# A change to a kernel

A Trainium2 kernel in Tile for eight cores. Each change is traced through the code before it is run; then its result is given, and at the end why.

## The reference

~~~python
import numpy as np
import jax
import jax.numpy as jnp
def _softmax(x, axis=-1):
    return jax.nn.softmax(x, axis=axis)
def _gelu(x):
    return jax.nn.gelu(x, approximate=True)
def _silu(x):
    return jax.nn.silu(x)
def _sigmoid(x):
    return jax.nn.sigmoid(x)
def _layernorm(x, axis=-1, eps=1e-5):
    m = jnp.mean(x, axis=axis, keepdims=True)
    v = jnp.var(x, axis=axis, keepdims=True)
    return (x - m) / jnp.sqrt(v + eps)
def _scatter_add(tgt, idx, src, axis=0):
    return tgt.at[idx].add(src)
def _segment_sum(src, seg, n):
    return jax.ops.segment_sum(src, seg, n)
kernel_name = 'mk_adj_preln_d1_adj_512_c73bf2'
def setup_float32(seed: int = 0):
    np.random.seed(seed)
    _w = jnp.asarray
    def _rec_inputs():
        import jax
        import jax.numpy as jnp
        _gk = jax.random.key(0)
        x = -0.0002928 + 1 * jax.random.normal(jax.random.fold_in(_gk, 1), (16, 1024, 512), jnp.float32)
        _w = (1.0 + jnp.arange(1024, dtype=jnp.float32)) ** -0.5
        _w = _w / _w.mean()
        _pij = jnp.clip(0.0078125 * _w[:, None] * _w[None, :], 0.0, 1.0)
        _a = jax.random.uniform(jax.random.fold_in(_gk, 2), (1024, 1024)) < _pij
        _a = jnp.logical_or(_a, jnp.eye(1024, dtype=bool))
        _af = _a.astype(jnp.float32)
        adj = _af
        return x, adj
    x, adj = _rec_inputs()
    def _L0_gnn_setup():
        import jax, jax.numpy as jnp
        import numpy as np
        B, N, D = (4, 2048, 512)
        H, HD = (8, 64)
        key = jax.random.key(0)
        ks = jax.random.split(key, 6)
        x = jax.random.normal(ks[0], (B, N, D), dtype=jnp.float32)
        adj = (jax.random.uniform(ks[1], (N, N)) < 0.1).astype(jnp.float32)
        adj = jnp.maximum(adj, jnp.eye(N, dtype=jnp.float32))
        s = 0.02
        Wq = jax.random.normal(ks[2], (D, H * HD), dtype=jnp.float32) * s
        Wk = jax.random.normal(ks[3], (D, H * HD), dtype=jnp.float32) * s
        Wv = jax.random.normal(ks[4], (D, H * HD), dtype=jnp.float32) * s
        bq = jnp.zeros((H * HD,), dtype=jnp.float32)
        bk = jnp.zeros((H * HD,), dtype=jnp.float32)
        bv = jnp.zeros((H * HD,), dtype=jnp.float32)
        return {'x': x, 'adj': adj, 'Wq': Wq, 'bq': bq, 'Wk': Wk, 'bk': bk, 'Wv': Wv, 'bv': bv}
    _L0_gnn_all = _L0_gnn_setup()
    _L0_gnn_in = {k: v for k, v in _L0_gnn_all.items() if k in ('Wq', 'bq', 'Wk', 'bk', 'Wv', 'bv', )}
    del _L0_gnn_all
    return {
        "x": x,
        "adj": adj,
        "L0_gnn_Wq": _L0_gnn_in["Wq"],
        "L0_gnn_bq": _L0_gnn_in["bq"],
        "L0_gnn_Wk": _L0_gnn_in["Wk"],
        "L0_gnn_bk": _L0_gnn_in["bk"],
        "L0_gnn_Wv": _L0_gnn_in["Wv"],
        "L0_gnn_bv": _L0_gnn_in["bv"],
    }
def reference_float32(x, adj, L0_gnn_Wq, L0_gnn_bq, L0_gnn_Wk, L0_gnn_bk, L0_gnn_Wv, L0_gnn_bv):
    import jax
    import jax.numpy as jnp
    def _L0_gnn_ref(x, adj, Wq, bq, Wk, bk, Wv, bv):
        import jax, jax.numpy as jnp
        import numpy as np
        B, N, D = (4, 2048, 512)
        H, HD = (8, 64)
        b, n, _ = x.shape
        q = (x @ Wq + bq).reshape(b, n, H, HD)
        k = (x @ Wk + bk).reshape(b, n, H, HD)
        v = (x @ Wv + bv).reshape(b, n, H, HD)
        scores = jnp.einsum('bihd,bjhd->bhij', q, k) / jnp.sqrt(jnp.float32(HD))
        mask = jnp.where(adj == 0, jnp.float32(-1000000000.0), jnp.float32(0.0))
        scores = scores + mask[None, None, :, :]
        weights = jax.nn.softmax(scores, axis=-1)
        out = jnp.einsum('bhij,bjhd->bihd', weights, v)
        return out.reshape(b, n, H * HD)
    h = jnp.maximum(_layernorm(x, axis=-1), 0.0)
    x = x + _L0_gnn_ref(h, adj, L0_gnn_Wq, L0_gnn_bq, L0_gnn_Wk, L0_gnn_bk, L0_gnn_Wv, L0_gnn_bv)
    return x
_drawn_inputs = setup_float32
def setup_float32(seed=0):
    import zlib
    import numpy as np
    out = dict(_drawn_inputs(seed))
    spreads = {'L0_gnn_bq': (0.0, 0.8), 'L0_gnn_bk': (0.0, 0.8), 'L0_gnn_bv': (0.0, 0.1)}
    factors = {'L0_gnn_Wq': 7.476, 'L0_gnn_Wk': 6.99}
    for name, (base, spread) in spreads.items():
        noise = np.random.default_rng([zlib.crc32(name.encode()), seed]).standard_normal(out[name].shape)
        drawn = base * np.exp(spread * noise) if base else spread * noise
        out[name] = jnp.asarray(drawn.astype(out[name].dtype))
    for name, factor in factors.items():
        out[name] = (out[name] * factor).astype(out[name].dtype)
    return out
def setup_inputs():
    return {k: jnp.asarray(v).astype(jnp.bfloat16) for k, v in setup_float32(0).items()}
def reference(**inputs):
    out = reference_float32(**{k: v.astype(jnp.float32) for k, v in inputs.items()})
    return jax.tree.map(lambda v: v.astype(jnp.bfloat16), out)
~~~

## The kernel

This version passes the check below.

~~~python
import concourse.bass as bass
import concourse.tile as tile
from concourse import mybir
from concourse.masks import make_identity
from concourse.libnrt import PhysicalAddress, get_dma_mask_from_physical, logical_to_physical_core_id
ACT = mybir.ActivationFunctionType
ALU = mybir.AluOpType
BF = mybir.dt.bfloat16
F32 = mybir.dt.float32
ET = mybir.EngineType
def input_shard_spec():
    return {}
def kernel(tc, ins, outs):
    nc = tc.nc
    x, adj = ins["x"], ins["adj"]
    wq, wk, wv = ins["L0_gnn_Wq"], ins["L0_gnn_Wk"], ins["L0_gnn_Wv"]
    bq, bk, bv = ins["L0_gnn_bq"], ins["L0_gnn_bk"], ins["L0_gnn_bv"]
    out = outs[0]
    with (
        tc.sbuf_pool(name="const", bufs=1) as cp,
        tc.sbuf_pool(name="work", bufs=1) as wp,
        tc.psum_pool(name="ps", bufs=1) as pp,
    ):
        xs = cp.tile([128, 16, 512], BF, name="xs")
        pid = nc.partition_id()
        xv = x.rearrange("b (t p) d -> p (b t) d", p=128)[:, bass.ds(pid * 16, 16), :]
        wq_s = cp.tile([128, 4, 512], BF, name="wq_s")
        wk_s = cp.tile([128, 4, 512], BF, name="wk_s")
        wv_s = cp.tile([128, 4, 512], BF, name="wv_s")
        adj_s = cp.tile([128, 8, 1024], BF, name="adj_s")
        bqk = cp.tile([128, 2, 4], BF, name="bqk")
        bv_s = cp.tile([128, 512], BF, name="bv_s")
        for t in range(4):
            nc.sync.dma_start(out=xs[:, t, :], in_=xv[:, t, :])
        nc.scalar.dma_start(out=wq_s[:], in_=wq.rearrange("(k p) n -> p k n", p=128))
        nc.scalar.dma_start(out=wk_s[:], in_=wk.rearrange("(k p) n -> p k n", p=128))
        for t in range(4, 8):
            nc.sync.dma_start(out=xs[:, t, :], in_=xv[:, t, :])
        with nc.allow_non_contiguous_dma("bias"):
            nc.gpsimd.dma_start(out=bqk[:, 0, :], in_=bq.rearrange("(h p) -> p h", p=128))
            nc.gpsimd.dma_start(out=bqk[:, 1, :], in_=bk.rearrange("(h p) -> p h", p=128))
        nc.gpsimd.dma_start(out=bv_s[:], in_=bv.rearrange("(o n) -> o n", o=1).broadcast_to([128, 512]))
        adj_v = adj.rearrange("(t p) k -> p t k", p=128)
        for t in range(4):
            nc.sync.dma_start(out=adj_s[:, 2 * t : 2 * t + 2, :], in_=adj_v[:, 2 * t : 2 * t + 2, :])
        nc.sync.dma_start(out=wv_s[:], in_=wv.rearrange("(k p) n -> p k n", p=128))
        for t in range(8, 16, 2):
            nc.sync.dma_start(out=xs[:, t : t + 2, :], in_=xv[:, t : t + 2, :])
        ident = cp.tile([128, 128], BF, name="ident")
        make_identity(nc, ident[:])
        neghalf = cp.tile([128, 4], F32, name="neghalf")
        nc.gpsimd.memset(neghalf[:], -0.5)
        bqk32 = cp.tile([128, 2, 4], F32, name="bqk32")
        nc.gpsimd.tensor_copy(bqk32[:], bqk[:])
        hT = [cp.tile([128, 4, 1024], BF, name=f"hT{b}") for b in range(2)]
        QT = [cp.tile([128, 4, 1024], BF, name=f"QT{b}") for b in range(2)]
        KT = [cp.tile([128, 4, 1024], BF, name=f"KT{b}") for b in range(2)]
        V = [cp.tile([128, 8, 8, 65], BF, name=f"V{b}") for b in range(2)]
        maskT = cp.tile([128, 8, 1024], BF, name="maskT")
        rec_all = cp.tile([128, 16, 2, 4], F32, name="rec_all")
        for b in range(2):
            nc.gpsimd.memset(V[b][:, :, :, 64:65], 1.0)
        mv = cp.tile([128, 16, 2], F32, name="mv")
        rstd = cp.tile([128, 16], F32, name="rstd")
        def ln_stats(t0, n):
            for t in range(t0, t0 + n):
                st = wp.tile([128, 6], F32, name="st", bufs=4)
                nc.vector.bn_stats(out=st[:], in_=xs[:, t, :])
                nc.vector.bn_aggr(out=mv[:, t, :], in_=st[:])
            nc.gpsimd.tensor_scalar(
                out=rstd[:, t0 : t0 + n], in0=mv[:, t0 : t0 + n, 1], scalar1=1e-5, scalar2=1.0, op0=ALU.add, op1=ALU.mult
            )
            nc.gpsimd.tensor_tensor(
                out=rstd[:, t0 : t0 + n], in0=rstd[:, t0 : t0 + n], in1=neghalf[:, :n], op=ALU.pow
            )
        def ln_tile(t, use_s=False):
            b, tt = divmod(t, 8)
            hn = wp.tile([128, 512], BF, name="hn", bufs=3)
            nc.vector.tensor_scalar(
                out=hn[:], in0=xs[:, t, :], scalar1=mv[:, t, 0:1], scalar2=rstd[:, t : t + 1],
                op0=ALU.subtract, op1=ALU.mult,
            )
            if use_s:
                ps = pp.tile([128, 4, 128], BF, name="tps", tag="S", bufs=3)
            else:
                ps = pp.tile([128, 4, 128], BF, name="tps", tag="F", bufs=1)
            for d in range(4):
                nc.tensor.transpose(ps[:, d, :], hn[:, d * 128 : (d + 1) * 128], ident[:])
            nc.scalar.activation(hT[b][:, :, tt * 128 : (tt + 1) * 128], ps[:], ACT.Relu)
        def adj_tile(k):
            ps = pp.tile([128, 8, 128], BF, name="tps", tag="S", bufs=3)
            for q in range(8):
                nc.tensor.transpose(ps[:, q, :], adj_s[:, q, k * 128 : (k + 1) * 128], ident[:])
            nc.vector.tensor_scalar(
                out=maskT[:, k, :], in0=ps[:].rearrange("p a b -> p (a b)"), scalar1=0.0, scalar2=None, op0=ALU.not_equal
            )
        flip = [0]
        def f_qk(b, which, hp, half):
            w, dst = (wq_s, QT[b]) if which == 0 else (wk_s, KT[b])
            ps = pp.tile([128, 512], F32, name="fps", tag="F", bufs=1)
            for d in range(4):
                nc.tensor.matmul(
                    ps[:], lhsT=w[:, d, hp * 128 : (hp + 1) * 128], rhs=hT[b][:, d, half * 512 : (half + 1) * 512],
                    start=(d == 0), stop=(d == 3),
                )
            dsl = dst[:, hp, half * 512 : (half + 1) * 512]
            flip[0] ^= 1
            if flip[0]:
                nc.scalar.activation(dsl, ps[:], ACT.Identity, bias=bqk32[:, which, hp : hp + 1])
            else:
                nc.vector.tensor_scalar(
                    out=dsl, in0=ps[:], scalar1=bqk32[:, which, hp : hp + 1], scalar2=None, op0=ALU.add
                )
        def f_v(b, kt):
            ps = pp.tile([128, 512], F32, name="fps", tag="F", bufs=1)
            for d in range(4):
                nc.tensor.matmul(
                    ps[:], lhsT=hT[b][:, d, kt * 128 : (kt + 1) * 128], rhs=wv_s[:, d, :],
                    start=(d == 0), stop=(d == 3),
                )
            nc.vector.tensor_tensor(
                out=V[b][:, kt, :, 0:64], in0=ps[:].rearrange("p (h d) -> p h d", h=8),
                in1=bv_s[:].rearrange("p (h d) -> p h d", h=8), op=ALU.add,
            )
        units = [(b, qh, hp) for b in range(2) for qh in range(2) for hp in range(4)]
        fill = {}
        def add(g, fn, *a):
            fill.setdefault(g, []).append((fn, a))
        for g, fs in enumerate([[0, 1], [2], [3], [4], [5, 6, 7]]):
            for k in fs:
                add(g, f_v, 0, k)
        add(1, f_qk, 0, 0, 1, 0)
        add(2, f_qk, 0, 1, 1, 0)
        add(3, f_qk, 0, 1, 1, 1)
        add(5, f_qk, 0, 0, 2, 0)
        add(6, f_qk, 0, 1, 2, 0)
        add(7, f_qk, 0, 1, 2, 1)
        add(8, f_qk, 0, 0, 3, 0)
        add(9, f_qk, 0, 1, 3, 0)
        add(10, f_qk, 0, 1, 3, 1)
        for hp in range(4):
            add(11 + 4 * hp, f_qk, 0, 0, hp, 1)
        for i, t in enumerate(range(8, 16)):
            add(12 + i + i // 3, ln_tile, t)
        add(24, f_qk, 1, 0, 0, 0)
        add(25, f_qk, 1, 1, 0, 0)
        add(26, f_qk, 1, 1, 0, 1)
        for k in range(4):
            add(27 + k, f_v, 1, k)
        for k in range(4, 8):
            add(27 + k, f_v, 1, k)
        add(32, f_qk, 1, 0, 1, 0)
        add(33, f_qk, 1, 1, 1, 0)
        add(35, f_qk, 1, 1, 1, 1)
        for hp in (2, 3):
            g0 = 36 + 4 * (hp - 2)
            add(g0, f_qk, 1, 0, hp, 0)
            add(g0 + 1, f_qk, 1, 1, hp, 0)
            add(g0 + 2, f_qk, 1, 1, hp, 1)
        for hp in range(4):
            add(44 + 4 * hp, f_qk, 1, 0, hp, 1)
        P = {}
        stage = {}
        tmps = {}
        def s_step(g):
            u, i = divmod(g, 4)
            b, qh, hp = units[u]
            Pt = wp.tile([128, 2, 2, 512], BF, name="P", bufs=9)
            P[(u, i)] = Pt
            for r in range(2):
                kt = 2 * i + r
                ps = pp.tile([128, 2, 512], F32, name="sps", tag="S", bufs=3)
                for j in range(2):
                    nc.tensor.matmul(
                        ps[:, j, :],
                        lhsT=KT[b][64 * j : 64 * j + 64, hp, kt * 128 : (kt + 1) * 128],
                        rhs=QT[b][64 * j : 64 * j + 64, hp, qh * 512 : (qh + 1) * 512],
                        start=True, stop=True,
                    )
                nc.scalar.activation(Pt[:, r, :, :], ps[:], ACT.Exp, scale=0.125)
        def mask_step(g):
            u, i = divmod(g, 4)
            b, qh, hp = units[u]
            Pt = P[(u, i)]
            m = maskT[:, 2 * i : 2 * i + 2, qh * 512 : (qh + 1) * 512]
            mb = m.unsqueeze(2).broadcast_to([128, 2, 2, 512])
            nc.vector.tensor_tensor(out=Pt[:], in0=Pt[:], in1=mb, op=ALU.mult)
        pvt = {}
        def pv_step(g):
            u, i = divmod(g, 4)
            b, qh, hp = units[u]
            j, half = divmod(i, 2)
            if half == 0:
                pvt[u] = pp.tile([128, 4, 65], F32, name="pv", tag="PV", bufs=1)
            pv = pvt[u]
            for kt in range(4 * half, 4 * half + 4):
                Pt = P[(u, kt // 2)]
                for qt in range(4):
                    nc.tensor.matmul(
                        pv[:, qt, :], lhsT=Pt[:, kt % 2, j, qt * 128 : (qt + 1) * 128],
                        rhs=V[b][:, kt, 2 * hp + j, :],
                        start=(kt == 0 and qt == 0), stop=(kt == 7 and qt == 3), skip_group_check=True,
                    )
        def epi_step(g):
            u, i = divmod(g, 4)
            b, qh, hp = units[u]
            j, half = divmod(i, 2)
            if half == 0:
                return
            pv = pvt[u]
            c, hpp = divmod(u, 2)
            if hpp == 0 and j == 0:
                stage[c] = wp.tile([128, 4, 256], BF, name="stg", bufs=2)
            if j == 0:
                tmps[u] = wp.tile([128, 4, 128], BF, name="tmp", bufs=2)
            tmp = tmps[u]
            rec = rec_all[:, u, j, :]
            nc.vector.reciprocal(out=rec, in_=pv[:, :, 64])
            nc.vector.tensor_tensor(
                out=tmp[:, :, 64 * j : 64 * j + 64], in0=pv[:, :, 0:64], in1=rec.unsqueeze(2).broadcast_to([128, 4, 64]), op=ALU.mult
            )
            if j == 1:
                t0 = b * 8 + qh * 4
                nc.vector.tensor_tensor(
                    out=stage[c][:, :, 128 * hpp : 128 * hpp + 128], in0=tmp[:],
                    in1=xs[:, t0 : t0 + 4, hp * 128 : (hp + 1) * 128], op=ALU.add,
                )
                if hpp == 1:
                    send(c)
        outv = out.rearrange("(r b) (t p) d -> p r b t d", b=2, p=128)
        def engines8(ps, pd):
            mask = get_dma_mask_from_physical(ps, pd)
            picked = [e for e in range(16) if mask >> e & 1][-8:]
            return sum(1 << e for e in picked)
        def send(c):
            b, qh, hp = units[2 * c]
            rows = slice(qh * 4, qh * 4 + 4)
            cols = slice(hp * 128, hp * 128 + 256)
            for arm in tc.SwitchCoreId([ET.Pool, ET.SP]):
                rank = arm.logical % 8
                if rank == 0:
                    if c == 0:
                        cc.wait_entry_barrier(synchronizes=[land])
                    nc.sync.dma_start(out=outv[:, 0, b, rows, cols], in_=stage[c][:])
                    cc.wait_inc(cc.sems[c], 56, acquire=[land[c]])
                    for r in range(1, 8):
                        nc.sync.dma_start(
                            out=outv[:, r, b, rows, cols], in_=land[c, r].rearrange("p (t d) -> p t d", t=4)
                        )
                else:
                    dst = logical_to_physical_core_id(arm.logical - rank, arm.node_id_4, trn_type="TRN2")
                    pa = PhysicalAddress.from_phys(dst, node_id=arm.node_id_4)
                    cc.remote_dma(
                        land[c, rank], stage[c][:].rearrange("p t d -> p (t d)"), remote_sem=cc.sems[c],
                        pid=pa.pnc, routing_id=pa.rid, dma_engine_mask=engines8(arm.pa.phys, dst),
                    )
        ln_stats(0, 4)
        for t in range(4):
            ln_tile(t, True)
        f_qk(0, 0, 0, 0)
        f_qk(0, 1, 0, 0)
        ln_stats(4, 4)
        for t in range(4, 8):
            ln_tile(t, True)
        f_qk(0, 1, 0, 1)
        for k in range(8):
            adj_tile(k)
        G = 64
        land = nc.dram_tensor("land", [8, 8, 128, 1024], BF, kind="Internal")[:]
        ctx = tc.collective(replica_groups=[list(range(8))], shared_outs=[land], sems=8)
        cc = ctx.__enter__()
        for g in range(G + 4):
            if g < G:
                s_step(g)
            if g >= 4:
                pv_step(g - 4)
            if g == 8:
                ln_stats(8, 4)
            if g == 10:
                ln_stats(12, 4)
            for fn, a in fill.get(g, []):
                fn(*a)
            if g >= 4:
                epi_step(g - 4)
            if g < G:
                mask_step(g)
        ctx.__exit__(None, None, None)
~~~

## The check

Each version is built for the chip and then run in the instruction-level simulator with its race detector on. The run must end, and the outputs must be finite and agree with the reference within bounds. A version can fail by a data race, a semaphore race, a deadlock, NaN or inf, wrong values, a read of memory that it has not written, or a refusal by the build. The simulator fills memory that was never written with NaN and refuses most reads of bytes that still belong to an earlier tile. Tile gives a tile its slot at its first write; tiles of one tag take their slots in the order in which the code first writes them, while other ready work may be reordered; a deadlock over slots is found when the kernel is built.

## Change 1, to the kernel above

~~~diff
--- before.py
+++ after.py
@@ -16,52 +16,73 @@
     wq, wk, wv = ins["L0_gnn_Wq"], ins["L0_gnn_Wk"], ins["L0_gnn_Wv"]
     bq, bk, bv = ins["L0_gnn_bq"], ins["L0_gnn_bk"], ins["L0_gnn_bv"]
     out = outs[0]
+    units = [(b, qh, hp) for b in range(2) for hp in range(4) for qh in range(2)]
+    pieces = [
+        (3, 0, range(0, 8), 0, 256),
+        (7, 0, range(0, 8), 256, 256),
+        (11, 1, range(0, 8), 0, 256),
+        (12, 1, range(0, 4), 256, 128),
+        (13, 1, range(4, 8), 256, 128),
+        (14, 1, range(0, 4), 384, 128),
+        (15, 1, range(4, 8), 384, 128),
+    ]
+    npieces = len(pieces)
+    place, opens = {}, set()
+    for u, (b, qh, hp) in enumerate(units):
+        for c, (last, pb, ts, c0, cn) in enumerate(pieces):
+            if pb == b and qh * 4 in ts and c0 <= hp * 128 < c0 + cn:
+                if c not in [p[0] for p in place.values()]:
+                    opens.add(u)
+                r0 = qh * 4 - ts[0]
+                place[u] = (c, slice(r0, r0 + 4), slice(hp * 128 - c0, hp * 128 - c0 + 128))
     with (
         tc.sbuf_pool(name="const", bufs=1) as cp,
         tc.sbuf_pool(name="work", bufs=1) as wp,
         tc.psum_pool(name="ps", bufs=1) as pp,
     ):
+        lands = [
+            nc.dram_tensor(f"land{c}", [8, 128, len(ts) * cn], BF, kind="Internal")[:]
+            for c, (_, _, ts, _, cn) in enumerate(pieces)
+        ]
         xs = cp.tile([128, 16, 512], BF, name="xs")
-        pid = nc.partition_id()
-        xv = x.rearrange("b (t p) d -> p (b t) d", p=128)[:, bass.ds(pid * 16, 16), :]
         wq_s = cp.tile([128, 4, 512], BF, name="wq_s")
         wk_s = cp.tile([128, 4, 512], BF, name="wk_s")
         wv_s = cp.tile([128, 4, 512], BF, name="wv_s")
-        adj_s = cp.tile([128, 8, 1024], BF, name="adj_s")
         bqk = cp.tile([128, 2, 4], BF, name="bqk")
         bv_s = cp.tile([128, 512], BF, name="bv_s")
-        for t in range(4):
-            nc.sync.dma_start(out=xs[:, t, :], in_=xv[:, t, :])
-        nc.scalar.dma_start(out=wq_s[:], in_=wq.rearrange("(k p) n -> p k n", p=128))
-        nc.scalar.dma_start(out=wk_s[:], in_=wk.rearrange("(k p) n -> p k n", p=128))
-        for t in range(4, 8):
-            nc.sync.dma_start(out=xs[:, t, :], in_=xv[:, t, :])
-        with nc.allow_non_contiguous_dma("bias"):
-            nc.gpsimd.dma_start(out=bqk[:, 0, :], in_=bq.rearrange("(h p) -> p h", p=128))
-            nc.gpsimd.dma_start(out=bqk[:, 1, :], in_=bk.rearrange("(h p) -> p h", p=128))
-        nc.gpsimd.dma_start(out=bv_s[:], in_=bv.rearrange("(o n) -> o n", o=1).broadcast_to([128, 512]))
-        adj_v = adj.rearrange("(t p) k -> p t k", p=128)
-        for t in range(4):
-            nc.sync.dma_start(out=adj_s[:, 2 * t : 2 * t + 2, :], in_=adj_v[:, 2 * t : 2 * t + 2, :])
-        nc.sync.dma_start(out=wv_s[:], in_=wv.rearrange("(k p) n -> p k n", p=128))
-        for t in range(8, 16, 2):
-            nc.sync.dma_start(out=xs[:, t : t + 2, :], in_=xv[:, t : t + 2, :])
         ident = cp.tile([128, 128], BF, name="ident")
-        make_identity(nc, ident[:])
         neghalf = cp.tile([128, 4], F32, name="neghalf")
-        nc.gpsimd.memset(neghalf[:], -0.5)
         bqk32 = cp.tile([128, 2, 4], F32, name="bqk32")
-        nc.gpsimd.tensor_copy(bqk32[:], bqk[:])
-        hT = [cp.tile([128, 4, 1024], BF, name=f"hT{b}") for b in range(2)]
+        hT = [cp.tile([128, 8, 4, 128], BF, name=f"hT{b}") for b in range(2)]
+        hn1 = cp.tile([128, 8, 512], BF, name="hn1")
         QT = [cp.tile([128, 4, 1024], BF, name=f"QT{b}") for b in range(2)]
         KT = [cp.tile([128, 4, 1024], BF, name=f"KT{b}") for b in range(2)]
         V = [cp.tile([128, 8, 8, 65], BF, name=f"V{b}") for b in range(2)]
         maskT = cp.tile([128, 8, 1024], BF, name="maskT")
         rec_all = cp.tile([128, 16, 2, 4], F32, name="rec_all")
-        for b in range(2):
-            nc.gpsimd.memset(V[b][:, :, :, 64:65], 1.0)
         mv = cp.tile([128, 16, 2], F32, name="mv")
         rstd = cp.tile([128, 16], F32, name="rstd")
+        pid = nc.sync.partition_id()
+        xv = x.rearrange("b (t p) d -> p (b t) d", p=128)[:, bass.ds(pid * 16, 16), :]
+        wqv = wq.rearrange("(k p) n -> p k n", p=128)
+        nc.scalar.dma_start(out=wq_s[:, 0:2, :], in_=wqv[:, 0:2, :])
+        for t in range(4):
+            nc.sync.dma_start(out=xs[:, t, :], in_=xv[:, t, :])
+        nc.scalar.dma_start(out=wq_s[:, 2:4, :], in_=wqv[:, 2:4, :])
+        nc.sync.dma_start(out=wk_s[:], in_=wk.rearrange("(k p) n -> p k n", p=128))
+        nc.sync.dma_start(out=xs[:, 4:6, :], in_=xv[:, 4:6, :])
+        nc.sync.dma_start(out=xs[:, 6:8, :], in_=xv[:, 6:8, :])
+        nc.sync.dma_start_transpose(out=maskT[:, :, 0:512], in_=adj[0:512, :])
+        nc.sync.dma_start(out=wv_s[:], in_=wv.rearrange("(k p) n -> p k n", p=128))
+        nc.sync.dma_start_transpose(out=maskT[:, :, 512:1024], in_=adj[512:1024, :])
+        for t in range(8, 16, 4):
+            nc.sync.dma_start(out=xs[:, t : t + 4, :], in_=xv[:, t : t + 4, :])
+        nc.gpsimd.memset(neghalf[:], -0.5)
+        make_identity(nc, ident[:])
+        with nc.allow_non_contiguous_dma("bias"):
+            nc.gpsimd.dma_start(out=bqk[:, 0, :], in_=bq.rearrange("(h p) -> p h", p=128))
+            nc.gpsimd.dma_start(out=bqk[:, 1, :], in_=bk.rearrange("(h p) -> p h", p=128))
+        nc.gpsimd.dma_start(out=bv_s[:], in_=bv.rearrange("(o n) -> o n", o=1).broadcast_to([128, 512]))
         def ln_stats(t0, n):
             for t in range(t0, t0 + n):
                 st = wp.tile([128, 6], F32, name="st", bufs=4)
@@ -73,103 +94,60 @@
             nc.gpsimd.tensor_tensor(
                 out=rstd[:, t0 : t0 + n], in0=rstd[:, t0 : t0 + n], in1=neghalf[:, :n], op=ALU.pow
             )
-        def ln_tile(t, use_s=False):
-            b, tt = divmod(t, 8)
-            hn = wp.tile([128, 512], BF, name="hn", bufs=3)
+        def psum(tag, shape, dt):
+            return pp.tile(shape, dt, name="f_" + tag, tag=tag, bufs=3 if tag == "S" else 1)
+        def ln_norm(t, hn):
             nc.vector.tensor_scalar(
-                out=hn[:], in0=xs[:, t, :], scalar1=mv[:, t, 0:1], scalar2=rstd[:, t : t + 1],
+                out=hn, in0=xs[:, t, :], scalar1=mv[:, t, 0:1], scalar2=rstd[:, t : t + 1],
                 op0=ALU.subtract, op1=ALU.mult,
             )
-            if use_s:
-                ps = pp.tile([128, 4, 128], BF, name="tps", tag="S", bufs=3)
-            else:
-                ps = pp.tile([128, 4, 128], BF, name="tps", tag="F", bufs=1)
+        def ln_tile(tag, t):
+            hn = wp.tile([128, 512], BF, name="hn", bufs=4)
+            ln_norm(t, hn[:])
+            ps = psum(tag, [128, 4, 128], BF)
             for d in range(4):
                 nc.tensor.transpose(ps[:, d, :], hn[:, d * 128 : (d + 1) * 128], ident[:])
-            nc.scalar.activation(hT[b][:, :, tt * 128 : (tt + 1) * 128], ps[:], ACT.Relu)
-        def adj_tile(k):
-            ps = pp.tile([128, 8, 128], BF, name="tps", tag="S", bufs=3)
-            for q in range(8):
-                nc.tensor.transpose(ps[:, q, :], adj_s[:, q, k * 128 : (k + 1) * 128], ident[:])
-            nc.vector.tensor_scalar(
-                out=maskT[:, k, :], in0=ps[:].rearrange("p a b -> p (a b)"), scalar1=0.0, scalar2=None, op0=ALU.not_equal
-            )
-        flip = [0]
-        def f_qk(b, which, hp, half):
+            nc.scalar.activation(hT[0][:, t, :, :], ps[:], ACT.Relu)
+        def mask_ne(half, k0, n):
+            m = maskT[:, k0 : k0 + n, half * 512 : (half + 1) * 512]
+            nc.vector.tensor_scalar(out=m, in0=m, scalar1=0.0, scalar2=None, op0=ALU.not_equal)
+        def bias_residual(t):
+            nc.gpsimd.tensor_tensor(out=xs[:, t, :], in0=xs[:, t, :], in1=bv_s[:], op=ALU.add)
+        def f_qk(tag, b, which, hp, half, eng=0):
             w, dst = (wq_s, QT[b]) if which == 0 else (wk_s, KT[b])
-            ps = pp.tile([128, 512], F32, name="fps", tag="F", bufs=1)
+            ps = psum(tag, [128, 512], F32)
             for d in range(4):
                 nc.tensor.matmul(
-                    ps[:], lhsT=w[:, d, hp * 128 : (hp + 1) * 128], rhs=hT[b][:, d, half * 512 : (half + 1) * 512],
+                    ps[:], lhsT=w[:, d, hp * 128 : (hp + 1) * 128], rhs=hT[b][:, 4 * half : 4 * half + 4, d, :],
                     start=(d == 0), stop=(d == 3),
                 )
             dsl = dst[:, hp, half * 512 : (half + 1) * 512]
-            flip[0] ^= 1
-            if flip[0]:
+            if eng:
                 nc.scalar.activation(dsl, ps[:], ACT.Identity, bias=bqk32[:, which, hp : hp + 1])
             else:
                 nc.vector.tensor_scalar(
                     out=dsl, in0=ps[:], scalar1=bqk32[:, which, hp : hp + 1], scalar2=None, op0=ALU.add
                 )
-        def f_v(b, kt):
-            ps = pp.tile([128, 512], F32, name="fps", tag="F", bufs=1)
+        def f_v(tag, b, kt, eng=0):
+            ps = psum(tag, [128, 512], F32)
             for d in range(4):
                 nc.tensor.matmul(
-                    ps[:], lhsT=hT[b][:, d, kt * 128 : (kt + 1) * 128], rhs=wv_s[:, d, :],
-                    start=(d == 0), stop=(d == 3),
-                )
-            nc.vector.tensor_tensor(
-                out=V[b][:, kt, :, 0:64], in0=ps[:].rearrange("p (h d) -> p h d", h=8),
-                in1=bv_s[:].rearrange("p (h d) -> p h d", h=8), op=ALU.add,
-            )
-        units = [(b, qh, hp) for b in range(2) for qh in range(2) for hp in range(4)]
-        fill = {}
-        def add(g, fn, *a):
-            fill.setdefault(g, []).append((fn, a))
-        for g, fs in enumerate([[0, 1], [2], [3], [4], [5, 6, 7]]):
-            for k in fs:
-                add(g, f_v, 0, k)
-        add(1, f_qk, 0, 0, 1, 0)
-        add(2, f_qk, 0, 1, 1, 0)
-        add(3, f_qk, 0, 1, 1, 1)
-        add(5, f_qk, 0, 0, 2, 0)
-        add(6, f_qk, 0, 1, 2, 0)
-        add(7, f_qk, 0, 1, 2, 1)
-        add(8, f_qk, 0, 0, 3, 0)
-        add(9, f_qk, 0, 1, 3, 0)
-        add(10, f_qk, 0, 1, 3, 1)
-        for hp in range(4):
-            add(11 + 4 * hp, f_qk, 0, 0, hp, 1)
-        for i, t in enumerate(range(8, 16)):
-            add(12 + i + i // 3, ln_tile, t)
-        add(24, f_qk, 1, 0, 0, 0)
-        add(25, f_qk, 1, 1, 0, 0)
-        add(26, f_qk, 1, 1, 0, 1)
-        for k in range(4):
-            add(27 + k, f_v, 1, k)
-        for k in range(4, 8):
-            add(27 + k, f_v, 1, k)
-        add(32, f_qk, 1, 0, 1, 0)
-        add(33, f_qk, 1, 1, 1, 0)
-        add(35, f_qk, 1, 1, 1, 1)
-        for hp in (2, 3):
-            g0 = 36 + 4 * (hp - 2)
-            add(g0, f_qk, 1, 0, hp, 0)
-            add(g0 + 1, f_qk, 1, 1, hp, 0)
-            add(g0 + 2, f_qk, 1, 1, hp, 1)
-        for hp in range(4):
-            add(44 + 4 * hp, f_qk, 1, 0, hp, 1)
-        P = {}
-        stage = {}
-        tmps = {}
+                    ps[:], lhsT=hT[b][:, kt, d, :], rhs=wv_s[:, d, :], start=(d == 0), stop=(d == 3),
+                )
+            src = ps[:].rearrange("p (h d) -> p h d", h=8)
+            if eng:
+                nc.scalar.activation(V[b][:, kt, :, 0:64], src, ACT.Copy)
+            else:
+                nc.vector.tensor_copy(V[b][:, kt, :, 0:64], src)
+        P, pvt = {}, {}
         def s_step(g):
             u, i = divmod(g, 4)
             b, qh, hp = units[u]
-            Pt = wp.tile([128, 2, 2, 512], BF, name="P", bufs=9)
+            Pt = wp.tile([128, 2, 2, 512], BF, name="P", bufs=11)
             P[(u, i)] = Pt
             for r in range(2):
                 kt = 2 * i + r
-                ps = pp.tile([128, 2, 512], F32, name="sps", tag="S", bufs=3)
+                ps = psum("S", [128, 2, 512], F32)
                 for j in range(2):
                     nc.tensor.matmul(
                         ps[:, j, :],
@@ -178,22 +156,22 @@
                         start=True, stop=True,
                     )
                 nc.scalar.activation(Pt[:, r, :, :], ps[:], ACT.Exp, scale=0.125)
-        def mask_step(g):
+        def mask_step(g, split=False):
             u, i = divmod(g, 4)
             b, qh, hp = units[u]
             Pt = P[(u, i)]
-            m = maskT[:, 2 * i : 2 * i + 2, qh * 512 : (qh + 1) * 512]
-            mb = m.unsqueeze(2).broadcast_to([128, 2, 2, 512])
-            nc.vector.tensor_tensor(out=Pt[:], in0=Pt[:], in1=mb, op=ALU.mult)
-        pvt = {}
-        def pv_step(g):
-            u, i = divmod(g, 4)
+            for r0, n in ((0, 1), (1, 1)) if split else ((0, 2),):
+                m = maskT[:, 2 * i + r0 : 2 * i + r0 + n, qh * 512 : (qh + 1) * 512]
+                nc.vector.tensor_tensor(
+                    out=Pt[:, r0 : r0 + n], in0=Pt[:, r0 : r0 + n],
+                    in1=m.unsqueeze(2).broadcast_to([128, n, 2, 512]), op=ALU.mult,
+                )
+        def pv_mms(u, j, kts, tag):
             b, qh, hp = units[u]
-            j, half = divmod(i, 2)
-            if half == 0:
-                pvt[u] = pp.tile([128, 4, 65], F32, name="pv", tag="PV", bufs=1)
-            pv = pvt[u]
-            for kt in range(4 * half, 4 * half + 4):
+            if 0 in kts:
+                pvt[(u, j)] = psum(tag, [128, 4, 65], F32)
+            pv = pvt[(u, j)]
+            for kt in kts:
                 Pt = P[(u, kt // 2)]
                 for qt in range(4):
                     nc.tensor.matmul(
@@ -201,31 +179,31 @@
                         rhs=V[b][:, kt, 2 * hp + j, :],
                         start=(kt == 0 and qt == 0), stop=(kt == 7 and qt == 3), skip_group_check=True,
                     )
-        def epi_step(g):
-            u, i = divmod(g, 4)
+        tmps, stages = {}, {}
+        def epilogue(u, j):
             b, qh, hp = units[u]
-            j, half = divmod(i, 2)
-            if half == 0:
-                return
-            pv = pvt[u]
-            c, hpp = divmod(u, 2)
-            if hpp == 0 and j == 0:
-                stage[c] = wp.tile([128, 4, 256], BF, name="stg", bufs=2)
+            pv = pvt[(u, j)]
             if j == 0:
                 tmps[u] = wp.tile([128, 4, 128], BF, name="tmp", bufs=2)
             tmp = tmps[u]
             rec = rec_all[:, u, j, :]
             nc.vector.reciprocal(out=rec, in_=pv[:, :, 64])
             nc.vector.tensor_tensor(
-                out=tmp[:, :, 64 * j : 64 * j + 64], in0=pv[:, :, 0:64], in1=rec.unsqueeze(2).broadcast_to([128, 4, 64]), op=ALU.mult
+                out=tmp[:, :, 64 * j : 64 * j + 64], in0=pv[:, :, 0:64],
+                in1=rec.unsqueeze(2).broadcast_to([128, 4, 64]), op=ALU.mult,
             )
             if j == 1:
-                t0 = b * 8 + qh * 4
-                nc.vector.tensor_tensor(
-                    out=stage[c][:, :, 128 * hpp : 128 * hpp + 128], in0=tmp[:],
-                    in1=xs[:, t0 : t0 + 4, hp * 128 : (hp + 1) * 128], op=ALU.add,
-                )
-                if hpp == 1:
+                t0 = qh * 4
+                c, rows, cols = place[u]
+                if u in opens:
+                    _, _, ts, _, cn = pieces[c]
+                    stages[c] = wp.tile([128, len(ts), cn], BF, name=f"stg{cn}", bufs=2)
+                eng = nc.vector if u == 15 else nc.gpsimd
+                eng.tensor_tensor(
+                    out=stages[c][:, rows, cols], in0=tmp[:],
+                    in1=xs[:, b * 8 + t0 : b * 8 + t0 + 4, hp * 128 : (hp + 1) * 128], op=ALU.add,
+                )
+                if u == pieces[c][0]:
                     send(c)
         outv = out.rearrange("(r b) (t p) d -> p r b t d", b=2, p=128)
         def engines8(ps, pd):
@@ -233,55 +211,105 @@
             picked = [e for e in range(16) if mask >> e & 1][-8:]
             return sum(1 << e for e in picked)
         def send(c):
-            b, qh, hp = units[2 * c]
-            rows = slice(qh * 4, qh * 4 + 4)
-            cols = slice(hp * 128, hp * 128 + 256)
+            _, b, ts, c0, cn = pieces[c]
+            n = len(ts)
+            rows, cols = slice(ts[0], ts[-1] + 1), slice(c0, c0 + cn)
             for arm in tc.SwitchCoreId([ET.Pool, ET.SP]):
                 rank = arm.logical % 8
                 if rank == 0:
                     if c == 0:
-                        cc.wait_entry_barrier(synchronizes=[land])
-                    nc.sync.dma_start(out=outv[:, 0, b, rows, cols], in_=stage[c][:])
-                    cc.wait_inc(cc.sems[c], 56, acquire=[land[c]])
+                        cc.wait_entry_barrier(synchronizes=lands)
+                    nc.sync.dma_start(out=outv[:, 0, b, rows, cols], in_=stages[c][:])
+                    cc.wait_inc(cc.sems[c], 56, acquire=[lands[c]])
                     for r in range(1, 8):
                         nc.sync.dma_start(
-                            out=outv[:, r, b, rows, cols], in_=land[c, r].rearrange("p (t d) -> p t d", t=4)
+                            out=outv[:, r, b, rows, cols], in_=lands[c][r].rearrange("p (t d) -> p t d", t=n)
                         )
                 else:
                     dst = logical_to_physical_core_id(arm.logical - rank, arm.node_id_4, trn_type="TRN2")
                     pa = PhysicalAddress.from_phys(dst, node_id=arm.node_id_4)
                     cc.remote_dma(
-                        land[c, rank], stage[c][:].rearrange("p t d -> p (t d)"), remote_sem=cc.sems[c],
+                        lands[c][rank], stages[c][:].rearrange("p t d -> p (t d)"), remote_sem=cc.sems[c],
                         pid=pa.pnc, routing_id=pa.rid, dma_engine_mask=engines8(arm.pa.phys, dst),
                     )
-        ln_stats(0, 4)
-        for t in range(4):
-            ln_tile(t, True)
-        f_qk(0, 0, 0, 0)
-        f_qk(0, 1, 0, 0)
-        ln_stats(4, 4)
-        for t in range(4, 8):
-            ln_tile(t, True)
-        f_qk(0, 1, 0, 1)
-        for k in range(8):
-            adj_tile(k)
+        nc.gpsimd.tensor_copy(bqk32[:], bqk[:])
+        for b in range(2):
+            nc.gpsimd.memset(V[b][:, :, :, 64:65], 1.0)
+        D = 6
         G = 64
-        land = nc.dram_tensor("land", [8, 8, 128, 1024], BF, kind="Internal")[:]
-        ctx = tc.collective(replica_groups=[list(range(8))], shared_outs=[land], sems=8)
-        cc = ctx.__enter__()
-        for g in range(G + 4):
-            if g < G:
-                s_step(g)
-            if g >= 4:
-                pv_step(g - 4)
-            if g == 8:
-                ln_stats(8, 4)
-            if g == 10:
-                ln_stats(12, 4)
-            for fn, a in fill.get(g, []):
-                fn(*a)
-            if g >= 4:
-                epi_step(g - 4)
-            if g < G:
-                mask_step(g)
+        pre = {g: [] for g in range(G + D + 1)}
+        post = {g: [] for g in range(G + D + 1)}
+        def qk(b, which, hp, half):
+            return lambda tag: f_qk(tag, b, which, hp, half, eng=1 - which)
+        def vv(b, kt):
+            return lambda tag: f_v(tag, b, kt)
+        pre[2] = [vv(0, 0)]
+        post[2] = [qk(0, 0, 0, 1)]
+        pre[3], post[3] = [vv(0, 1)], [vv(0, 2)]
+        pre[4], post[4] = [vv(0, 3)], [vv(0, 4)]
+        pre[5], post[5] = [vv(0, 5)], [vv(0, 6)]
+        pre[6], post[6] = [vv(0, 7)], [qk(0, 1, 1, 0)]
+        pre[7] = [qk(0, 0, 1, 0)]
+        queue = [qk(0, 1, 1, 1), qk(0, 0, 1, 1)]
+        for hp in (2, 3):
+            queue += [qk(0, 1, hp, 0), qk(0, 0, hp, 0), qk(0, 1, hp, 1), qk(0, 0, hp, 1)]
+        queue += [qk(1, 1, 0, 0), qk(1, 0, 0, 0), qk(1, 1, 0, 1)] + [vv(1, k) for k in range(4)]
+        queue += [qk(1, 0, 0, 1)] + [vv(1, k) for k in range(4, 8)]
+        queue += [qk(1, 1, 1, 0), qk(1, 0, 1, 0)]
+        n1 = len(queue)
+        for n, f in enumerate(queue):
+            pre[8 + n * 31 // n1].append(f)
+        queue = [qk(1, 1, 1, 1), qk(1, 0, 1, 1)]
+        for hp in (2, 3):
+            queue += [qk(1, 1, hp, 0), qk(1, 0, hp, 0), qk(1, 1, hp, 1), qk(1, 0, hp, 1)]
+        for n, f in enumerate(queue):
+            pre[40 + 2 * n].append(f)
+        with tc.manual_schedule(engines={ET.PE, ET.Activation, ET.DVE}):
+            ln_stats(0, 2)
+            ln_stats(2, 2)
+            for t in range(4):
+                ln_tile("S", t)
+            f_qk("F", 0, 0, 0, 0, eng=1)
+            f_qk("PV", 0, 1, 0, 0, eng=0)
+            ln_stats(4, 2)
+            ln_stats(6, 2)
+            cc = None
+            for g in range(G + D):
+                if g < G:
+                    s_step(g)
+                if g == 0:
+                    ln_tile("F", 4)
+                    ln_tile("PV", 5)
+                if g == 1:
+                    ln_tile("F", 6)
+                    ln_tile("PV", 7)
+                    f_qk("F", 0, 1, 0, 1, eng=0)
+                    mask_ne(0, 0, 8)
+                for n, f in enumerate(pre[g]):
+                    f("F")
+                if 1 <= g <= G:
+                    mask_step(g - 1)
+                if g >= D:
+                    u, i = divmod(g - D, 4)
+                    j, half = divmod(i, 2)
+                    pv_mms(u, j, range(4 * half, 4 * half + 4), "PV")
+                    if half == 1:
+                        epilogue(u, j)
+                for n, f in enumerate(post[g]):
+                    f("PV" if g < D else "F")
+                if g == 4:
+                    mask_ne(1, 0, 8)
+                if g in (7, 8, 9, 10):
+                    ln_stats(2 * g - 6, 2)
+                if g in (11, 12):
+                    for t in range(4):
+                        ln_norm(4 * g - 36 + t, hn1[:, 4 * g - 44 + t, :])
+                if g == 12:
+                    h2 = hn1[:].rearrange("p t d -> p (t d)")
+                    nc.vector.tensor_scalar(out=h2, in0=h2, scalar1=0.0, scalar2=None, op0=ALU.max)
+                    nc.sync.dma_start_transpose(out=hT[1][:].rearrange("p t d q -> p (t d) q"), in_=h2)
+                    for t in range(16):
+                        bias_residual(t)
+                    ctx = tc.collective(replica_groups=[list(range(8))], shared_outs=lands, sems=npieces)
+                    cc = ctx.__enter__()
         ctx.__exit__(None, None, None)
~~~

### Trace

1. Hunks in order.
 - `units` becomes (b, hp, qh). Seven `pieces` with `place`/`opens`, and one DRAM tensor per piece in `lands`.
 - Loads reordered: `adj_s` and PE adj transposes give way to `dma_start_transpose` into `maskT`. `hT` becomes [128,8,4,128]; `hn1` is new.
 - `psum(tag,...)` shares tags S (3), F (1), PV (1). `mask_ne` works in place on `maskT`. `bias_residual` adds `bv_s` into `xs`. `f_v` loses its bias add. P goes from 9 to 11 bufs.
 - `mask_step` runs one trip late; PV lags by `D = 6`.
 - `epilogue` uses gpsimd for the residual (vector for u=15), with stage tags `stg256`/`stg128`.
 - `send` uses `lands[c]`; `manual_schedule` fixes the order on PE, Activation and DVE; the collective is entered at g == 12.

2. Pieces. u=0..3 are (0,0,0),(0,0,1),(0,1,0),(0,1,1): piece 0, columns 0:256, rows 0:8, closed by u=3. u=4..7 give piece 1, u=8..11 piece 2, and u=12, 13, 14, 15 pieces 3, 4, 5, 6. For u=13, (1,2,1), ts[0]=4, so r0=0. `opens` holds 0,4,8,12,13,14,15, so each stage tile is created before use. Land sizes are 8*256=2048 and 4*128=512, equal to the flattened stages. Does 56 still fit? Seven senders, eight engines each, one semaphore per piece: yes.

3. Adj transpose. `maskT[:, :, 0:512]` from `adj[0:512,:]` must give maskT[p,k,q]=adj[q,128k+p], the layout the removed `adj_tile` made. 512 rows are a multiple of 16, the dtype is 2 bytes and the target is SBUF, which matches the Trainium skill's DMA page. `mask_ne(0,0,8)` is traced at g=1 ahead of `mask_step(0)`; `mask_ne(1,0,8)` at g=4 ahead of `mask_step(4)` at g=5, the first with qh=1. Written before read. All transposes leave from the sync queue, so no second transposing stream exists.

4. Second transpose. h2 is [128,4096], c=t*4+d, so hT[1][p,t,d,q]=h2[q,128(4t+d)+p], as f_qk and f_v index it. Relu precedes it as a max with 0. It is traced at g=12, and the first reader is queue index 10.

5. Fill schedule by hand. n1=2+8+3+4+1+4+2=24, trip 8+n*31//24. Index 0 (K hp1 half 1) lands at 8, needed by s_step(10). Index 1 (Q hp1 half 1) at 9, needed at 12. Indices 2,3,4,5 at 10,11,13,14 for needs 16,16,18,20. Indices 6..9 at 15,17,18,19 for needs from 24. Indices 10,11,12 at 20,22,23 for 32,32,34; index 17 at 29 for 36. The last V index, 21, is at 35; PV of u=8 begins at g=38. Second queue: 40,42,44,46,48,50,52,54,56,58 against 42,44,48,48,50,52,56,56,58,60. For batch 0, `vv(0,0..7)` finish at pre[6], ahead of the PV at g=6 that reads kt 0..3. All in time.

6. Startup. K half 1 for hp0 is traced at g=1 after tiles 4..7, before s_step(2). Q hp0 half 1 is in post[2], before s_step(4).

7. Can the fixed order deadlock on slots? PSUM: S takes 3 slots of 2 banks, F one, PV one, eight banks. At g<6 post fills use PV and each is evacuated in its own call; from g=6 the open PV group holds it and post uses F. P: tile 0 is last read at PV step 2, g=8; the write into its slot is at s_step(11). Tile 11's slot is thus free three trips ahead. Stage tags have two bufs; their release needs only the outgoing DMA. No cycle is visible.

8. PV accumulation. One `start` at kt=0, qt=0 clears the bank's bits, and later first touches of other columns overwrite, as the Trainium skill's PSUM page describes. No other matmul enters that bank while the group is open.

9. Collective. `cc` is set at the end of g=12; send(0) follows epilogue(3,1), PV step 15, g=21. It exists by then. `ctx.__exit__` falls after the `manual_schedule` block closes, whereas the entry was inside; nothing printed says the builder minds.

10. gpsimd's bias and residual adds touch `xs`, `bv_s`, `tmp` and stages, all SBUF, so no PSUM operand reaches them. The matmul rhs [128,4,128] holds 512 columns against ps [128,512].

11. Bias of V. `f_v` now stores only h@Wv; since the weights sum to 1, bv may instead be added to the residual. The only lines doing so are `for t in range(16): bias_residual(t)` at g == 12. Does every residual read come after? `epilogue(u, j)` runs when half == 1, with g-D=4u+2j+1. For u=0, j=1: g-D=3, g=9. There `in1=xs[:, b * 8 + t0 : ...]` reads xs[:,0:4,0:128], traced three trips before the bias add. Tile's tracked dependency makes the later in-place write wait for this read, so the read gets plain x deterministically, with no race.

12. Next units: u=1, j=1 is PV step 7, g=13, after the addition; u=15 is later still. So only u=0 misses it. Could another line give u=0 its bias? V has none, `bqk32` carries only bq and bk, and the stage is sent as it is. None does.

13. Size. `L0_gnn_bv` has spread 0.1, drawn nonzero. Batch 0 of each core, rows 0:512, columns 0:128 lacks bv: one sixteenth of the output, with errors of about 0.1 and up to about 0.25, far above bf16 rounding of values near 1. Earlier norms are unaffected, since `ln_norm` for tiles 8..15 precedes the add.

14. Weighing: the missing bias on unit 0 is certain on every schedule and finite. The out-of-order context exit and the builder's handling of the transposes are only possible troubles. Whether the bounds tolerate a 0.1 deviation on one sixteenth of elements is not printed; it looks too large. The forecast is wrong values.

Verdict before the run: it gives wrong values (chance of passing: 13 in 100).

### Result

The version gave wrong values.

~~~text
AssertionError: relative error 2.379271e-02 > 2e-2
assert 0.02379270535280384 < 0.02
~~~

## Why change 1 failed

Another version passed the same check. Against the failing version:

~~~diff
--- before.py
+++ after.py
@@ -297,6 +297,9 @@
                         epilogue(u, j)
                 for n, f in enumerate(post[g]):
                     f("PV" if g < D else "F")
+                if g == 2:
+                    for t in range(8):
+                        bias_residual(t)
                 if g == 4:
                     mask_ne(1, 0, 8)
                 if g in (7, 8, 9, 10):
@@ -308,7 +311,7 @@
                     h2 = hn1[:].rearrange("p t d -> p (t d)")
                     nc.vector.tensor_scalar(out=h2, in0=h2, scalar1=0.0, scalar2=None, op0=ALU.max)
                     nc.sync.dma_start_transpose(out=hT[1][:].rearrange("p t d q -> p (t d) q"), in_=h2)
-                    for t in range(16):
+                    for t in range(8, 16):
                         bias_residual(t)
                     ctx = tc.collective(replica_groups=[list(range(8))], shared_outs=lands, sems=npieces)
                     cc = ctx.__enter__()
~~~

The changed `f_v` no longer adds `bv_s`; it copies `h@Wv` into V. The softmax weights sum to 1, so the bias may be added to the residual instead, and the only lines that do it are `for t in range(16): bias_residual(t)` under `if g == 12:`. With `D = 6`, `epilogue(u, j)` runs at g = 6 + 4u + 2j + 1. For u=0, j=1 that is g = 9, and it reads `xs[:, b * 8 + t0 : b * 8 + t0 + 4, hp * 128 : (hp + 1) * 128]`, tiles 0 to 3, columns 0 to 127. The in-place add is traced three trips later, and Tile keeps the traced order of read and write, so unit 0 leaves without its bias. Unit 1 reads at g = 13, after it.

One unit of sixteen, 1/16 of each core's output, lacks a term of spread 0.1. The formula of the check's relative error is not printed; taken as a root mean square over the whole output, the loss is roughly 0.1·√(1/16) = 0.025, divided by an output size of about 1 to 1.1 and shifted by the draw of 128 values: in line with the printed 2.379e-02 against 2e-2.

The repair adds `if g == 2:` with tiles 0 to 7, before g = 9, and leaves tiles 8 to 15 at g = 12. That restores the term; it is a cure. A chip following the same dependencies would give the same wrong output.

The trace in hindsight. The forecast was right, and by the real cause. Step 11 decided it: the residual read at g = 9 against the add at g = 12; step 12 rightly limits the loss to u=0.

The triples of step 2 are in loop order (b, hp, qh), while the stored tuples remain (b, qh, hp). Recounted: n1 = 24 and the trips in step 5, P reuse at `s_step(11)` after the g = 8 reads, 7 × 8 = 56.

Step 9 left the exit outside `manual_schedule` resting on unseen builder code, and step 14 left the bound unprinted. The result settles both: the build and run reached the comparison, and the bound is 2e-2, missed only narrowly. The passing version keeps that same exit.

To carry over. When a bias is moved from one operand to an in-place update of another buffer, compute the loop trip of the first read of that buffer that needs the updated value (here the residual read) and check that the update is traced before it, and after the reads that need the old value (here the norm's); dependency tracking preserves a wrong program order.
